# A change to a kernel

A Trainium2 kernel in Tile for eight cores. Each change is traced through the code before it is run; then its result is given, and at the end why.

## The inputs

From the reference program:

~~~python
kernel_name = 'mk_adj_preln_d1_adj_r2_7eca2c'
_drawn_inputs = setup_float32
def setup_float32(seed: int=0):
    np.random.seed(seed)
    _w = jnp.asarray
    def _rec_inputs():
        import jax
        import jax.numpy as jnp
        _gk = jax.random.key(0)
        x = -0.0002928 + 1 * jax.random.normal(jax.random.fold_in(_gk, 1), (8, 1024, 256), jnp.float32)
        _a = jax.random.bernoulli(jax.random.fold_in(_gk, 2), 0.00390625, (1024, 1024))
        _af = _a.astype(jnp.float32)
        adj = _af
        return (x, adj)
    x, adj = _rec_inputs()
    def _L0_gnn_setup():
        import jax, jax.numpy as jnp
        import numpy as np
        B, N, D, H = (4, 1024, 256, 8)
        HD = D // H
        key = jax.random.key(0)
        ks = jax.random.split(key, 10)
        x = jax.random.normal(ks[0], (B, N, D), dtype=jnp.float32)
        adj = (jax.random.uniform(ks[1], (N, N)) < 0.1).astype(jnp.float32)
        s = 1.0 / np.sqrt(D)
        Wq = jax.random.normal(ks[2], (D, D), dtype=jnp.float32) * s
        Wk = jax.random.normal(ks[3], (D, D), dtype=jnp.float32) * s
        Wv = jax.random.normal(ks[4], (D, D), dtype=jnp.float32) * s
        Wo = jax.random.normal(ks[5], (D, D), dtype=jnp.float32) * s
        bq = jnp.zeros((D,), jnp.float32)
        bk = jnp.zeros((D,), jnp.float32)
        bv = jnp.zeros((D,), jnp.float32)
        bo = jnp.zeros((D,), jnp.float32)
        return {'x': x, 'adj': adj, 'Wq': Wq, 'bq': bq, 'Wk': Wk, 'bk': bk, 'Wv': Wv, 'bv': bv, 'Wo': Wo, 'bo': bo}
    _L0_gnn_all = _L0_gnn_setup()
    _L0_gnn_in = {k: v for k, v in _L0_gnn_all.items() if k in ('Wq', 'bq', 'Wk', 'bk', 'Wv', 'bv', 'Wo', 'bo')}
    del _L0_gnn_all
    return {'x': x, 'adj': adj, 'L0_gnn_Wq': _L0_gnn_in['Wq'], 'L0_gnn_bq': _L0_gnn_in['bq'], 'L0_gnn_Wk': _L0_gnn_in['Wk'], 'L0_gnn_bk': _L0_gnn_in['bk'], 'L0_gnn_Wv': _L0_gnn_in['Wv'], 'L0_gnn_bv': _L0_gnn_in['bv'], 'L0_gnn_Wo': _L0_gnn_in['Wo'], 'L0_gnn_bo': _L0_gnn_in['bo']}
def setup_float32(seed=0):
    import zlib
    import numpy as np
    out = dict(_drawn_inputs(seed))
    spreads = {'L0_gnn_bq': (0.0, 0.664),
     'L0_gnn_bk': (0.0, 0.8),
     'L0_gnn_bv': (0.0, 0.1),
     'L0_gnn_bo': (0.0, 0.1)}
    factors = {}
    for name, (base, spread) in spreads.items():
        noise = np.random.default_rng([zlib.crc32(name.encode()), seed]).standard_normal(out[name].shape)
        drawn = base * np.exp(spread * noise) if base else spread * noise
        out[name] = jnp.asarray(drawn.astype(out[name].dtype))
    for name, factor in factors.items():
        out[name] = (out[name] * factor).astype(out[name].dtype)
    return out
def setup_inputs():
    return {k: jnp.asarray(v).astype(jnp.bfloat16) for k, v in setup_float32(0).items()}
~~~

## The kernel

This version passes the check below. Lines that stand in the diff are not repeated here, as marked.

~~~python
import math
import concourse.bass as bass
import concourse.tile as tile
from concourse import mybir
BF = mybir.dt.bfloat16
F32 = mybir.dt.float32
ACT = mybir.ActivationFunctionType
ALU = mybir.AluOpType
AX = mybir.AxisListType
N, D, H, HD = 1024, 256, 8, 32
NT = 8
EPS = 1e-5
# ... lines 13 to 18 stand in the diff
def kernel(tc, ins, outs):
    nc = tc.nc
    out = outs[0]
    with tc.sbuf_pool(name="const", bufs=1) as cp:
        oki, kept = fast(tc, ins, out, cp)
        ok = nc.values_load(oki[:], min_val=0, max_val=1)
        with tc.If(ok == 0):
            fallback(tc, out, *kept)
# ... lines 27 to 40 stand in the diff
        for nm in ("Wq", "Wk", "Wv", "Wo"):
            W[nm] = cp.tile([128, 2, D], BF, name=nm)
        def loadw(eng, nm):
            eng.dma_start(out=W[nm][:], in_=ins["L0_gnn_" + nm].rearrange("(c p) e -> p c e", p=128))
        adjs = cp.tile([128, NT, N], BF, name="adjs")
        av_ = adj.rearrange("(p t) k -> p t k", t=NT)
        bqk = cp.tile([128, 3, 2], BF, name="bqk")
        bo = cp.tile([128, D], BF, name="bo")
        def loadb(eng, j, nm):
            eng.dma_start(out=bqk[:, j, :], in_=ins["L0_gnn_" + nm].rearrange("(c p) -> p c", p=128))
        nc.sync.dma_start(out=xs[:, 0:2, :], in_=xv[:, 0:2, :])
        loadw(nc.scalar, "Wq")
# ... lines 53 to 92 stand in the diff
        st = cp.tile([128, NT, 6], F32, name="st")
        mv = cp.tile([128, NT, 2], F32, name="mv")
# ... lines 95 to 141 stand in the diff
                for kc in range(2):
                    nc.tensor.matmul(
# ... lines 144 to 235 stand in the diff
                    r = 32 * (hp * 2 + j)
                    kt = kt0 + kj
                    nc.tensor.matmul(
                        S[:, j, kj, :], lhsT=KT[r : r + 32, hg, kt * 128 : kt * 128 + 128],
# ... lines 240 to 387 stand in the diff
    with (
        tc.sbuf_pool(name="fb", bufs=1) as fp,
        tc.sbuf_pool(name="fbw", bufs=1) as fw,
        tc.psum_pool(name="fbS", bufs=1) as fS,
        tc.psum_pool(name="fbX", bufs=1) as fX,
    ):
        mine = fp.tile([128, NT, D], BF, name="fmine")
        Qh = fp.tile([HD, H, N], BF, name="Qh")
        Kh = fp.tile([HD, H, N], BF, name="Kh")
        for h in range(H):
            r = 32 * (h % 4)
            nc.sync.dma_start(out=Qh[:, h, :], in_=QT[r : r + 32, h // 4, :])
            nc.sync.dma_start(out=Kh[:, h, :], in_=KT[r : r + 32, h // 4, :])
        with tc.For_i(0, NT) as t:
            madd = fw.tile([128, NT, 128], F32, name="madd")
            nc.vector.tensor_scalar(
                madd[:], adjs[:, bass.ds(t, 1), :].rearrange("q o (p t) -> q (o t) p", t=NT), 1.0, 1e9,
                ALU.subtract, ALU.mult,
            )
            on = fw.tile([128, D], BF, name="fon")
            for h in range(H):
                S = fS.tile([128, N], F32, name="fS")
                for c in range(2):
                    nc.tensor.matmul(
                        S[:, c * 512 : c * 512 + 512], lhsT=Qh[:, h, bass.ds(t * 128, 128)],
                        rhs=Kh[:, h, c * 512 : c * 512 + 512], start=True, stop=True,
                    )
                sm = fw.tile([128, N], F32, name="fsm")
                nc.vector.scalar_tensor_tensor(
                    sm[:], S[:], SCALE, madd[:].rearrange("q t p -> q (t p)"), ALU.mult, ALU.add
                )
                mx = fw.tile([128, 1], F32, name="fmx")
                nc.vector.reduce_max(mx[:], sm[:], axis=AX.X)
                nc.vector.tensor_scalar_mul(mx[:], mx[:], -1.0)
                P = fw.tile([128, N], BF, name="fP")
                den = fw.tile([128, 1], F32, name="fden")
                nc.scalar.activation(P[:], sm[:], ACT.Exp, bias=mx[:], accum_out=den[:])
                nc.vector.reciprocal(den[:], den[:])
                pt = fX.tile([128, NT, 128], BF, name="fpt")
                for kt in range(NT):
                    nc.tensor.transpose(pt[:, kt, :], P[:, kt * 128 : kt * 128 + 128], ident[:])
                PT = fw.tile([128, NT, 128], BF, name="fPT")
                nc.vector.tensor_copy(PT[:], pt[:])
                o = fX.tile([128, HD], F32, name="fo")
                for kt in range(NT):
                    nc.tensor.matmul(
                        o[:], lhsT=PT[:, kt, :], rhs=V[:, kt, h, 0:HD], start=kt == 0, stop=kt == NT - 1
                    )
                nc.vector.tensor_scalar_mul(on[:, h * HD : h * HD + HD], o[:], den[:])
            po = fX.tile([128, 2, 128], BF, name="fpo")
            for hg in range(2):
                nc.tensor.transpose(po[:, hg, :], on[:, hg * 128 : hg * 128 + 128], ident[:])
            oT = fw.tile([128, 2, 128], BF, name="foT")
            nc.vector.tensor_copy(oT[:], po[:])
            pr = fX.tile([128, D], F32, name="fpr")
            for hg in range(2):
                nc.tensor.matmul(pr[:], lhsT=oT[:, hg, :], rhs=Wo[:, hg, :], start=hg == 0, stop=hg == 1)
            nc.vector.tensor_tensor(
                mine[:, bass.ds(t, 1), :].rearrange("q o d -> q (o d)"), pr[:],
                xr[:, bass.ds(t, 1), :].rearrange("q o d -> q (o d)"), ALU.add,
            )
        every = fp.tile([128, 8, NT, D], BF, name="fevery")
        with tc.collective(replica_groups=[list(range(8))], shared_outs=[every[:]], sems=1) as cc:
            inc = cc.remote_dma_broadcast_einops(
                every[:], mine[:], remote_sem=cc.sems[0], repeat="R p t d -> S p R t d"
            )
            cc.wait_inc(cc.sems[0], inc, acquire=[every[:]])
        nc.sync.dma_start(out=out.rearrange("r (p t) d -> p r t d", t=NT), in_=every[:])
~~~

## The check

Each version is built for the chip and then run in the instruction-level simulator with its race detector on. The run must end, and the outputs must be finite and agree with the reference within bounds. A version can fail by a data race, a semaphore race, a deadlock, NaN or inf, wrong values, a read of memory that it has not written, or a refusal by the build. The simulator fills memory that was never written with NaN and refuses most reads of bytes that still belong to an earlier tile. Tile gives a tile its slot at its first write; tiles of one tag take their slots in the order in which the code first writes them, while other ready work may be reordered; a deadlock over slots is found when the kernel is built.

## Change 1, to the kernel above

~~~diff
--- before.py
+++ after.py
@@ -13,6 +13,8 @@
 SCALE = 1.0 / math.sqrt(HD)
 CHUNKS = [(0, 2), (2, 2), (4, 2), (6, 1), (7, 1)]
 VW = HD + 1
+GROUPS = [(0, 1), (2,), (3,), (4,)]
+EBUFS = 8
 SAFE = 30.0
 def input_shard_spec():
     return {"x": (("core_a", "core_b", "hbm"), None, None)}
@@ -27,14 +29,17 @@
 def fast(tc, ins, out, cp):
     nc = tc.nc
     x, adj = ins["x"], ins["adj"]
+    engines = {
+        mybir.EngineType.PE, mybir.EngineType.DVE, mybir.EngineType.Activation, mybir.EngineType.Pool,
+    }
     with (
-        tc.sbuf_pool(name="work", bufs=4) as wp,
+        tc.sbuf_pool(name="work", bufs=2) as wp,
+        tc.sbuf_pool(name="escore", bufs=EBUFS) as ep,
         tc.psum_pool(name="psS", bufs=2) as psS,
         tc.psum_pool(name="psX", bufs=2) as psX,
         tc.psum_pool(name="psA", bufs=1) as psA,
-        tc.manual_schedule(engines={mybir.EngineType.PE, mybir.EngineType.DVE, mybir.EngineType.Activation}),
+        tc.manual_schedule(engines=engines),
     ):
-        nc.scalar.preload_act_table_set("natural_log_exp_and_others")
         xs = cp.tile([128, NT, D], BF, name="xs")
         xv = x[0].rearrange("(p t) d -> p t d", t=NT)
         W = {}
@@ -53,40 +58,37 @@
         nc.sync.dma_start(out=xs[:, 2:4, :], in_=xv[:, 2:4, :])
         loadb(nc.scalar, 0, "bq")
         loadw(nc.sync, "Wk")
+        loadb(nc.scalar, 1, "bk")
+        nc.scalar.preload_act_table_set("natural_log_exp_and_others")
+        nc.sync.dma_start(out=adjs[:, 0:2, :], in_=av_[:, 0:2, :])
         nc.sync.dma_start(out=xs[:, 4:8, :], in_=xv[:, 4:8, :])
-        loadb(nc.scalar, 1, "bk")
-        nc.sync.dma_start(out=adjs[:, 0:2, :], in_=av_[:, 0:2, :])
         loadw(nc.sync, "Wv")
         nc.sync.dma_start(out=adjs[:, 2:4, :], in_=av_[:, 2:4, :])
-        nc.sync.dma_start(out=adjs[:, 4:6, :], in_=av_[:, 4:6, :])
-        nc.sync.dma_start(out=adjs[:, 6:8, :], in_=av_[:, 6:8, :])
+        nc.sync.dma_start(out=adjs[:, 4:8, :], in_=av_[:, 4:8, :])
         loadw(nc.sync, "Wo")
         loadb(nc.sync, 2, "bv")
         nc.sync.dma_start(out=bo[:], in_=ins["L0_gnn_bo"][:].partition_broadcast(128))
         ident = cp.tile([128, 128], BF, name="ident")
         onesf = cp.tile([128, 128], BF, name="onesf")
-        epst = cp.tile([128, 1], F32, name="epst")
-        nc.gpsimd.memset(epst[:], EPS)
+        onesn = cp.tile([128, 128], BF, name="onesn")
         nc.gpsimd.memset(onesf[:], 1.0)
         nc.gpsimd.affine_select(
             out=ident[:], in_=onesf[:], pattern=[[-1, 128]], compare_op=ALU.is_equal,
             fill=0.0, base=0, channel_multiplier=1,
         )
+        expo = cp.tile([128, 2], F32, name="expo")
+        nc.gpsimd.memset(expo[:], -0.5)
+        bqk32 = cp.tile([128, 3, 2], F32, name="bqk32")
+        nc.gpsimd.tensor_copy(bqk32[:, 0], bqk[:, 0])
+        nc.gpsimd.tensor_copy(bqk32[:, 1], bqk[:, 1])
         V = cp.tile([128, NT, H, VW], BF, name="V")
         nc.gpsimd.memset(V[:, :, :, HD : HD + 1], 1.0)
-        headsum = cp.tile([128, 4, 4], BF, name="headsum")
-        nc.gpsimd.memset(headsum[:], 0.0)
-        for h in range(4):
-            nc.gpsimd.memset(headsum[32 * h : 32 * h + 32, :, h : h + 1], 1.0)
-        hsum2 = cp.tile([128, 2, 8], BF, name="hsum2")
-        nc.gpsimd.memset(hsum2[:], 0.0)
-        for g in range(2):
-            nc.gpsimd.tensor_copy(hsum2[:, g, 4 * g : 4 * g + 4], headsum[:, 0, :])
-        V8 = cp.tile([128, H, VW], BF, name="V8")
-        nc.gpsimd.memset(V8[:, :, HD : HD + 1], 1.0 / 128)
-        bqk32 = cp.tile([128, 3, 2], F32, name="bqk32")
-        nc.gpsimd.tensor_copy(bqk32[:, 0:2], bqk[:, 0:2])
-        nc.gpsimd.tensor_copy(bqk32[:, 2], bqk[:, 2])
+        nc.gpsimd.memset(onesn[:], 1.0 / N)
+        hsum = cp.tile([128, 2, 8], BF, name="hsum")
+        nc.gpsimd.memset(hsum[:], 0.0)
+        for h in range(H):
+            r = 32 * (h % 4)
+            nc.gpsimd.memset(hsum[r : r + 32, h // 4, h : h + 1], 1.0)
         hT = cp.tile([128, 2, N], BF, name="hT")
         QT = cp.tile([128, 2, N], BF, name="QT")
         KT = cp.tile([128, 2, N], BF, name="KT")
@@ -95,47 +97,55 @@
         rstd = cp.tile([128, NT], F32, name="rstd")
         hn = cp.tile([128, NT, D], BF, name="hn")
         AT = cp.tile([128, NT, N], BF, name="AT")
-        empty = cp.tile([128, N], BF, name="empty")
+        lone = cp.tile([128, NT], F32, name="lone")
+        diag = cp.tile([128, NT, 128], BF, name="diag")
         xr = cp.tile([128, NT, D], F32, name="xr")
-        Vs = cp.tile([128, D], F32, name="Vs")
-        def stats(p):
+        Vm = cp.tile([128, H * VW], BF, name="Vm")
+        def stats(p, t):
+            nc.vector.bn_stats(st[:, t, :], xs[:, t, :])
+        def aggr(p):
             sl = slice(2 * p, 2 * p + 2)
             for t in (2 * p, 2 * p + 1):
-                nc.vector.bn_stats(st[:, t, :], xs[:, t, :])
-            for t in (2 * p, 2 * p + 1):
                 nc.vector.bn_aggr(mv[:, t, :], st[:, t, :])
-            nc.scalar.activation(rstd[:, sl], mv[:, sl, 1], ACT.Ln, bias=epst[:])
-            nc.scalar.activation(rstd[:, sl], rstd[:, sl], ACT.Exp, scale=-0.5)
-        pts = {}
-        def normed(p):
-            pts[p] = psX.tile([128, 2, 256], BF, name="pt", tag="x")
-            for t in (2 * p, 2 * p + 1):
+            nc.gpsimd.tensor_scalar(rstd[:, sl], mv[:, sl, 1], EPS, None, ALU.add)
+            nc.gpsimd.tensor_tensor(rstd[:, sl], rstd[:, sl], expo[:], ALU.pow)
+        def norm(t, eng):
+            if eng == "v":
                 nc.vector.tensor_scalar(
                     hn[:, t, :], xs[:, t, :], mv[:, t, 0:1], rstd[:, t : t + 1], ALU.subtract, ALU.mult
                 )
-                for kc in range(2):
-                    nc.tensor.transpose(
-                        pts[p][:, kc, (t % 2) * 128 : (t % 2) * 128 + 128],
-                        hn[:, t, kc * 128 : kc * 128 + 128], ident[:],
-                    )
+            else:
+                c = wp.tile([128, D], F32, name="cent")
+                nc.gpsimd.tensor_tensor(c[:], xs[:, t, :], mv[:, t, 0:1].to_broadcast([128, D]), ALU.subtract)
+                nc.gpsimd.tensor_tensor(hn[:, t, :], c[:], rstd[:, t : t + 1].to_broadcast([128, D]), ALU.mult)
+        pts = {}
+        have_at, have_v = set(), set()
+        def flip(p, t):
+            if t == 2 * p:
+                pts[p] = psX.tile([128, 2, 256], BF, name="pt", tag="x")
+            for kc in range(2):
+                nc.tensor.transpose(
+                    pts[p][:, kc, (t % 2) * 128 : (t % 2) * 128 + 128],
+                    hn[:, t, kc * 128 : kc * 128 + 128], ident[:],
+                )
         def relu(p):
             nc.vector.tensor_scalar_max(hT[:, :, p * 256 : p * 256 + 256], pts.pop(p)[:], 0.0)
-        def proj(p, nm, hgs, eng):
+        def proj(p, what, eng):
             cs = slice(p * 256, p * 256 + 256)
-            dst, b = (QT, 0) if nm == "Wq" else (KT, 1)
-            ps = psX.tile([128, len(hgs), 256], F32, name="ps_p", tag="x")
-            for j, hg in enumerate(hgs):
+            ps = psX.tile([128, len(what), 256], F32, name="ps_p", tag="x")
+            for j, (nm, hg) in enumerate(what):
                 for kc in range(2):
                     nc.tensor.matmul(
                         ps[:, j, :], lhsT=W[nm][:, kc, hg * 128 : hg * 128 + 128],
                         rhs=hT[:, kc, cs], start=kc == 0, stop=kc == 1,
                     )
-            for j, hg in enumerate(hgs):
+            for j, (nm, hg) in enumerate(what):
+                dst, b = (QT, 0) if nm == "Wq" else (KT, 1)
                 if eng[j] == "v":
                     nc.vector.tensor_scalar_add(dst[:, hg, cs], ps[:, j, :], bqk32[:, b, hg : hg + 1])
                 else:
                     nc.scalar.activation(dst[:, hg, cs], ps[:, j, :], ACT.Identity, bias=bqk32[:, b, hg : hg + 1])
-        def projv(p, eng):
+        def projv(p):
             psv = psX.tile([128, 2, D], F32, name="ps_v", tag="x")
             for j in range(2):
                 t = 2 * p + j
@@ -144,92 +154,103 @@
                         psv[:, j, :], lhsT=hT[:, kc, t * 128 : t * 128 + 128], rhs=W["Wv"][:, kc, :],
                         start=kc == 0, stop=kc == 1,
                     )
+            have_v.add(p)
             o = V[:, 2 * p : 2 * p + 2, :, 0:HD].rearrange("p t h d -> p (t h) d")
-            i = psv[:].rearrange("p t (h d) -> p (t h) d", d=HD)
-            if eng == "v":
-                nc.vector.tensor_copy(o, i)
-            else:
-                nc.scalar.copy(o, i)
-        def adj_t(t):
-            pa = psX.tile([128, NT, 128], BF, name="pa", tag="x")
-            for kt in range(NT):
-                nc.tensor.transpose(pa[:, kt, :], adjs[:, t, bass.ds(kt, 128, step=NT)], ident[:])
-            nc.vector.tensor_copy(AT[:, :, t * 128 : t * 128 + 128], pa[:])
+            nc.vector.tensor_copy(o, psv[:].rearrange("p t (h d) -> p (t h) d", d=HD))
+        def adj_t(t, half):
+            ks = range(4 * half, 4 * half + 4)
+            pa = psX.tile([128, 4, 128], BF, name="pa", tag="x")
+            for kt in ks:
+                nc.tensor.transpose(pa[:, kt - ks[0], :], adjs[:, t, bass.ds(kt, 128, step=NT)], ident[:])
+            have_at.add((t, half))
+            nc.vector.tensor_copy(AT[:, ks[0] : ks[0] + 4, t * 128 : t * 128 + 128], pa[:])
         def degree(t0, nt):
-            qs = slice(t0 * 128, (t0 + nt) * 128)
-            ps = psX.tile([128, nt * 128], F32, name="ps_deg", tag="x")
-            for kt in range(NT):
-                nc.tensor.matmul(ps[:], lhsT=onesf[:], rhs=AT[:, kt, qs], start=kt == 0, stop=kt == NT - 1)
-            nc.vector.tensor_single_scalar(empty[:, qs], ps[:], 0.0, ALU.is_equal)
-        def mean_v():
-            vv = Vs[:].rearrange("p (h d) -> p h d", d=HD)
-            nc.gpsimd.tensor_tensor(vv, V[:, 0, :, 0:HD], V[:, 1, :, 0:HD], ALU.add)
-            for t in range(2, NT):
-                nc.gpsimd.tensor_tensor(vv, vv, V[:, t, :, 0:HD], ALU.add)
-            nc.gpsimd.tensor_scalar(V8[:, :, 0:HD], vv, 1.0 / N, None, ALU.mult)
+            ps = psX.tile([128, nt], F32, name="ps_deg", tag="x")
+            for j in range(nt):
+                q0 = (t0 + j) * 128
+                for kt in range(NT):
+                    nc.tensor.matmul(
+                        ps[:, j : j + 1], lhsT=AT[:, kt, q0 : q0 + 128], rhs=onesf[:, 0:1],
+                        start=kt == 0, stop=kt == NT - 1,
+                    )
+            nc.vector.tensor_single_scalar(lone[:, t0 : t0 + nt], ps[:], 0.0, ALU.is_equal)
+            for t in range(t0, t0 + nt):
+                nc.gpsimd.tensor_tensor(
+                    diag[:, t, :], ident[:], lone[:, t : t + 1].to_broadcast([128, 128]), ALU.mult
+                )
+        mean_ps = []
+        def mean_v(part):
+            if part == 0:
+                mean_ps.append(psX.tile([128, H * VW], F32, name="ps_m", tag="x"))
+            for t in range(4 * part, 4 * part + 4):
+                nc.tensor.matmul(
+                    mean_ps[0][:], lhsT=onesn[:], rhs=V[:, t].rearrange("p h d -> p (h d)"),
+                    start=t == 0, stop=t == NT - 1,
+                )
+            if part == 1:
+                nc.vector.tensor_copy(Vm[:], mean_ps[0][:])
         cb = cp.tile([128, D], F32, name="cb")
         def out_bias():
+            nc.gpsimd.tensor_copy(bqk32[:, 2], bqk[:, 2])
             bvb = cp.tile([128, 2, 128], BF, name="bvb")
             for c in range(2):
-                nc.gpsimd.tensor_scalar(bvb[:, c, :], onesf[:], bqk32[:, 2, c : c + 1], None, ALU.mult)
+                nc.vector.tensor_scalar_mul(bvb[:, c, :], onesf[:], bqk32[:, 2, c : c + 1])
             psc = psX.tile([128, D], F32, name="psc", tag="x")
             for c in range(2):
                 nc.tensor.matmul(psc[:], lhsT=bvb[:, c, :], rhs=W["Wo"][:, c, :], start=c == 0, stop=c == 1)
             nc.vector.tensor_tensor(cb[:], psc[:], bo[:], ALU.add)
-        def residual(t0, nt):
-            for t in range(t0, t0 + nt):
-                nc.gpsimd.tensor_tensor(xr[:, t, :], xs[:, t, :], cb[:], ALU.add)
+        def residual(t):
+            nc.gpsimd.tensor_tensor(xr[:, t, :], xs[:, t, :], cb[:], ALU.add)
         sqr = cp.tile([128, 2, 2, N], BF, name="sqr")
         nrm = cp.tile([8, 2, 2], F32, name="nrm")
-        bnd = cp.tile([8, 3], F32, name="bnd")
+        bnd = cp.tile([8, 2], F32, name="bnd")
         bndb = cp.tile([8, 1], BF, name="bndb")
         okm = cp.tile([1, 1], F32, name="okm")
         okall = cp.tile([1, 8], F32, name="okall")
         okf = cp.tile([1, 1], F32, name="okf")
         oki = cp.tile([1, 1], mybir.dt.int32, name="oki")
-        def guard_sq(i, hg):
+        def guard_sq(i, hg, half):
             src = (QT, KT)[i]
-            nc.gpsimd.tensor_tensor(sqr[:, i, hg], src[:, hg], src[:, hg], ALU.mult)
+            sl = slice(half * 512, half * 512 + 512)
+            nc.gpsimd.tensor_tensor(sqr[:, i, hg, sl], src[:, hg, sl], src[:, hg, sl], ALU.mult)
         def guard_sum(i, half):
             ps = psX.tile([8, 512], F32, name="ps_g", tag="x")
             for hg in range(2):
                 nc.tensor.matmul(
-                    ps[:], lhsT=hsum2[:, hg, :], rhs=sqr[:, i, hg, half * 512 : half * 512 + 512],
+                    ps[:], lhsT=hsum[:, hg, :], rhs=sqr[:, i, hg, half * 512 : half * 512 + 512],
                     start=hg == 0, stop=hg == 1,
                 )
             nc.vector.reduce_max(nrm[:, i, half : half + 1], ps[:], axis=AX.X)
-        def guard_flag():
-            nc.vector.tensor_tensor(bnd[:, 0:2], nrm[:, :, 0], nrm[:, :, 1], ALU.max)
+        def guard_bound():
+            nc.vector.tensor_tensor(bnd[:], nrm[:, :, 0], nrm[:, :, 1], ALU.max)
             nc.vector.tensor_tensor(bndb[:], bnd[:, 0:1], bnd[:, 1:2], ALU.mult)
             ps = psX.tile([1, 8], F32, name="ps_b", tag="x")
             nc.tensor.matmul(ps[:], lhsT=bndb[:], rhs=ident[0:8, 0:8], start=True, stop=True)
             nc.vector.reduce_max(okm[:], ps[:], axis=AX.X)
-        def guard_share():
-            with tc.collective(replica_groups=[list(range(8))], shared_outs=[okall[:]], sems=1) as cc:
-                inc = cc.remote_dma_broadcast_einops(
-                    okall[:], okm[:], remote_sem=cc.sems[0], repeat="R p f -> S p (R f)"
-                )
-                cc.wait_inc(cc.sems[0], inc, acquire=[okall[:]])
+        def guard_flag():
             nc.vector.tensor_single_scalar(okall[:], okall[:], (SAFE / SCALE) ** 2, ALU.is_le)
             nc.vector.tensor_reduce(okf[:], okall[:], axis=AX.X, op=ALU.min)
             nc.vector.tensor_copy(oki[:], okf[:])
         steps = []
-        first, end = [], []
         for ci, (t0, nt) in enumerate(CHUNKS):
-            first.append(len(steps))
-            for kt0 in range(0, NT, 4 // nt):
-                for hg in range(2):
-                    steps.append((ci, t0, nt, hg, kt0))
-            end.append(len(steps) - 1)
-        K = len(steps)
-        LAG = 2
-        accs, Es, Ps = {}, {}, {}
-        def scores(k, hp):
+            kts = range(0, NT, 4 // nt)
+            if ci == 0:
+                steps += [(ci, t0, nt, hg, kt0) for kt0 in kts for hg in range(2)]
+            else:
+                steps += [(ci, t0, nt, hg, kt0) for hg in range(2) for kt0 in kts]
+        U = 2 * len(steps)
+        ufirst = [2 * next(k for k, s in enumerate(steps) if s[0] == c) for c in range(len(CHUNKS))]
+        left = {}
+        for s in steps:
+            left[s[0], s[3]] = left.get((s[0], s[3]), 0) + 2
+        accs, Es = {}, {}
+        def scores(u):
+            k, hp = divmod(u, 2)
             ci, t0, nt, hg, kt0 = steps[k]
             ktn, nq = 4 // nt, nt * 128
             qs = slice(t0 * 128, t0 * 128 + nq)
             if hp == 0:
-                Es[k] = wp.tile([128, 4, ktn, nq], BF, name="E")
+                Es[k] = ep.tile([128, 4, ktn, nq], BF, name="E")
             S = psS.tile([128, 2, ktn, nq], F32, name="S", tag="s")
             for kj in range(ktn):
                 for j in range(2):
@@ -240,148 +261,218 @@
                         rhs=QT[r : r + 32, hg, qs], start=True, stop=True, tile_position=(r, 0),
                     )
             nc.scalar.activation(Es[k][:, 2 * hp : 2 * hp + 2], S[:], ACT.Exp, scale=SCALE)
-        def masked(k):
+        def masked(u):
+            k, hp = divmod(u, 2)
             ci, t0, nt, hg, kt0 = steps[k]
             ktn, nq = 4 // nt, nt * 128
-            qs = slice(t0 * 128, t0 * 128 + nq)
-            E = Es.pop(k)
-            P = Ps[k] = wp.tile([128, 4, ktn, nq], BF, name="P")
-            am = AT[:, kt0 : kt0 + ktn, qs]
-            h0 = 0
-            if k < K - 3:
-                nc.gpsimd.tensor_tensor(P[:, 0], E[:, 0], am, ALU.mult)
-                h0 = 1
-            for a, b in ((h0, 2), (2, 4)):
-                nc.vector.tensor_tensor(
-                    P[:, a:b], E[:, a:b], am.unsqueeze(1).to_broadcast([128, b - a, ktn, nq]), ALU.mult
-                )
-        def attend(k):
+            E = Es[k]
+            am = AT[:, kt0 : kt0 + ktn, t0 * 128 : t0 * 128 + nq]
+            a, b = 2 * hp, 2 * hp + 2
+            if hp == 0 and u < U - 6:
+                nc.gpsimd.tensor_tensor(E[:, 0], E[:, 0], am, ALU.mult)
+                a = 1
+            nc.vector.tensor_tensor(
+                E[:, a:b], E[:, a:b], am.unsqueeze(1).to_broadcast([128, b - a, ktn, nq]), ALU.mult
+            )
+            return 335 if b - a == 1 else 602
+        def attend(u):
+            k, hp = divmod(u, 2)
             ci, t0, nt, hg, kt0 = steps[k]
-            if k == first[ci]:
-                accs[ci] = psA.tile([128, 2, 512], F32, name="acc", tag="a")
-            acc, P = accs[ci], Ps.pop(k)
-            for i in (1, 2, 3, 0):
-                h = hg * 4 + i
+            new = (ci, hg) not in accs
+            if new:
+                accs[ci, hg] = psA.tile([128, 512], F32, name=f"acc{hg}")
+            acc = accs[ci, hg]
+            for i in (2 * hp + 1, 2 * hp):
                 for kj in range(4 // nt):
                     for q in range(nt):
+                        o = q * 4 * VW + i * VW
                         nc.tensor.matmul(
-                            acc[:, q, h * VW : h * VW + VW], lhsT=P[:, i, kj, q * 128 : q * 128 + 128],
-                            rhs=V[:, kt0 + kj, h, :], start=(kt0 + kj == 0 and h == 1), stop=False,
-                            skip_group_check=True,
+                            acc[:, o : o + VW], lhsT=Es[k][:, i, kj, q * 128 : q * 128 + 128],
+                            rhs=V[:, kt0 + kj, hg * 4 + i, :], start=new, stop=False, skip_group_check=True,
                         )
-        ons, pos = {}, {}
-        def finish1(ci):
+                        new = False
+            if hp == 1:
+                Es.pop(k)
+            left[ci, hg] -= 1
+            return left[ci, hg] == 0
+        ons, oTs, mines = {}, {}, {}
+        def finish1(ci, hg):
             t0, nt = CHUNKS[ci]
-            acc = accs.pop(ci)
+            acc = accs.pop((ci, hg))
             for q in range(nt):
                 nc.tensor.matmul(
-                    acc[:, q, 0 : H * VW], lhsT=empty[:, (t0 + q) * 128 : (t0 + q) * 128 + 128],
-                    rhs=V8[:].rearrange("p h d -> p (h d)"), start=False, stop=True, skip_group_check=True,
-                )
-            a4 = acc[:, 0:nt, 0 : H * VW].rearrange("p q (h d) -> p q h d", d=VW)
-            rec = wp.tile([128, nt, H], F32, name="rec")
+                    acc[:, q * 4 * VW : (q + 1) * 4 * VW], lhsT=diag[:, t0 + q, :],
+                    rhs=Vm[:, hg * 4 * VW : (hg + 1) * 4 * VW], start=False, stop=True, skip_group_check=True,
+                )
+            a4 = acc[:, 0 : nt * 4 * VW].rearrange("p (q h d) -> p q h d", q=nt, d=VW)
+            rec = wp.tile([128, nt, 4], F32, name="rec")
             nc.vector.reciprocal(rec[:], a4[:, :, :, HD])
-            on = ons[ci] = wp.tile([128, nt, H, HD], BF, name="on")
+            on = ons[ci, hg] = wp.tile([128, nt, 4, HD], BF, name=f"on{hg}")
             nc.vector.tensor_tensor(
-                on[:], a4[:, :, :, 0:HD], rec[:].unsqueeze(3).to_broadcast([128, nt, H, HD]), ALU.mult
+                on[:], a4[:, :, :, 0:HD], rec[:].unsqueeze(3).to_broadcast([128, nt, 4, HD]), ALU.mult
             )
-        def finish2(ci):
+        def finish2(ci, hg):
             t0, nt = CHUNKS[ci]
-            on = ons.pop(ci)
-            pt = psX.tile([128, 2, nt * 128], BF, name="ptO", tag="x")
+            on = ons.pop((ci, hg))
+            pt = psX.tile([128, nt * 128], BF, name="ptO", tag="x")
             for q in range(nt):
-                for hg in range(2):
-                    nc.tensor.transpose(
-                        pt[:, hg, q * 128 : q * 128 + 128],
-                        on[:, q, hg * 4 : hg * 4 + 4, :].rearrange("p h d -> p (h d)"), ident[:],
-                    )
-            oT = ons[ci] = wp.tile([128, 2, nt * 128], BF, name="oT")
+                nc.tensor.transpose(
+                    pt[:, q * 128 : q * 128 + 128], on[:, q].rearrange("p h d -> p (h d)"), ident[:]
+                )
+            oT = oTs[ci, hg] = wp.tile([128, nt * 128], BF, name=f"oT{hg}")
             nc.vector.tensor_copy(oT[:], pt[:])
-        def finish3(ci):
+        group_of = {ci: g for g, cs in enumerate(GROUPS) for ci in cs}
+        def finish3(ci, q):
             t0, nt = CHUNKS[ci]
-            oT = ons.pop(ci)
-            po = psX.tile([128, nt, D], F32, name="po", tag="x")
-            for q in range(nt):
-                for hg in range(2):
-                    nc.tensor.matmul(
-                        po[:, q, :], lhsT=oT[:, hg, q * 128 : q * 128 + 128], rhs=W["Wo"][:, hg, :],
-                        start=hg == 0, stop=hg == 1,
-                    )
-            mine = cp.tile([128, nt, D], BF, name=f"mine{ci}")
-            every = cp.tile([128, 8, nt, D], BF, name=f"every{ci}")
-            nc.vector.tensor_tensor(mine[:], po[:], xr[:, t0 : t0 + nt, :], ALU.add)
-            with tc.collective(replica_groups=[list(range(8))], shared_outs=[every[:]], sems=1) as cc:
+            g = group_of[ci]
+            g0 = CHUNKS[GROUPS[g][0]][0]
+            gn = sum(CHUNKS[c][1] for c in GROUPS[g])
+            if g not in mines:
+                mines[g] = cp.tile([128, gn, D], BF, name=f"mine{g}")
+            po = psX.tile([128, D], F32, name="po", tag="x")
+            for hg in range(2):
+                nc.tensor.matmul(
+                    po[:], lhsT=oTs[ci, hg][:, q * 128 : q * 128 + 128], rhs=W["Wo"][:, hg, :],
+                    start=hg == 0, stop=hg == 1,
+                )
+            t = t0 + q
+            nc.vector.tensor_tensor(mines[g][:, t - g0, :], po[:], xr[:, t, :], ALU.add)
+        def share(g):
+            g0 = CHUNKS[GROUPS[g][0]][0]
+            mine = mines[g]
+            gn = mine.shape[1]
+            every = cp.tile([128, 8, gn, D], BF, name=f"every{g}")
+            flag = [okall[:]] if g == 0 else []
+            with tc.collective(replica_groups=[list(range(8))], shared_outs=[every[:]] + flag, sems=1) as cc:
                 inc = cc.remote_dma_broadcast_einops(
                     every[:], mine[:], remote_sem=cc.sems[0], repeat="R p t d -> S p R t d"
                 )
-                cc.wait_inc(cc.sems[0], inc, acquire=[every[:]])
+                if flag:
+                    inc += cc.remote_dma_broadcast_einops(
+                        okall[:], okm[:], remote_sem=cc.sems[0], repeat="R p f -> S p (R f)"
+                    )
+                cc.wait_inc(cc.sems[0], inc, acquire=[every[:]] + flag)
             ov = out.rearrange("r (p t) d -> p r t d", t=NT)
-            nc.sync.dma_start(out=ov[:, :, t0 : t0 + nt, :], in_=every[:])
-        extra = {}
-        def at(k, f, *a):
-            extra.setdefault(k, []).append((f, a))
-        at(0, proj, 0, "Wq", (1,), "v")
-        at(0, proj, 0, "Wk", (1,), "s")
-        at(0, normed, 1)
-        at(0, adj_t, 0)
-        at(0, relu, 1)
-        at(0, proj, 1, "Wk", (0, 1), "sv")
-        at(0, adj_t, 1)
-        at(0, projv, 0, "v")
-        for p in (1, 2, 3):
-            if p < 3:
-                at(2 * p - 1, normed, p + 1)
-                at(2 * p - 1, relu, p + 1)
-                at(2 * p, proj, p + 1, "Wk", (0, 1), "sv")
-            at(2 * p, projv, p, "s")
-        at(6, degree, 0, 2)
-        at(7, mean_v)
-        at(7, out_bias)
-        at(7, residual, 0, 2)
-        for ci in range(1, len(CHUNKS)):
+            nc.sync.dma_start(out=ov[:, :, g0 : g0 + gn, :], in_=every[:])
+        stats(0, 0)
+        stats(0, 1)
+        aggr(0)
+        for t in (0, 1):
+            norm(t, "v")
+            flip(0, t)
+        stats(1, 2)
+        relu(0)
+        stats(1, 3)
+        proj(0, (("Wq", 0), ("Wk", 0)), "vs")
+        aggr(1)
+        queue = []
+        def at(slot, due, pe, dve, f, *a):
+            queue.append((slot, due, pe, dve, f, a))
+        kk = (("Wk", 0), ("Wk", 1))
+        qq = (("Wq", 0), ("Wq", 1))
+        at(0, 1, 850, 660, proj, 0, (("Wq", 1), ("Wk", 1)), "vv")
+        at(0, 9, 0, 510, lambda: (norm(2, "v"), norm(3, "v")))
+        at(1, 9, 430, 330, lambda: (flip(1, 2), flip(1, 3), relu(1)))
+        at(2, 3, 850, 660, proj, 1, kk, "vv")
+        at(2, 9, 0, 900, lambda: (stats(2, 4), stats(2, 5), aggr(2), norm(4, "p"), norm(5, "p")))
+        at(3, 9, 430, 330, adj_t, 0, 0)
+        at(3, 9, 430, 330, adj_t, 0, 1)
+        at(4, 9, 0, 900, lambda: (stats(3, 6), stats(3, 7), aggr(3), norm(6, "p"), norm(7, "p")))
+        at(4, 9, 430, 330, lambda: (flip(2, 4), flip(2, 5), relu(2)))
+        at(5, 7, 850, 660, proj, 2, kk, "vv")
+        at(6, 9, 430, 330, adj_t, 1, 0)
+        at(6, 9, 430, 330, adj_t, 1, 1)
+        at(8, 11, 430, 330, lambda: (flip(3, 6), flip(3, 7), relu(3)))
+        at(9, 11, 850, 660, proj, 3, kk, "vv")
+        for p in range(4):
+            at(10 + p, 99, 850, 600, projv, p)
+        at(12, 15, 850, 660, proj, 1, qq, "vv")
+        at(16, 99, 430, 330, adj_t, 2, 0)
+        at(16, 99, 430, 330, adj_t, 2, 1)
+        at(17, 20, 450, 80, degree, 0, 2)
+        at(17, 99, 430, 330, adj_t, 3, 0)
+        at(17, 99, 430, 330, adj_t, 3, 1)
+        for j in range(2):
+            at(18, 20, 850, 300 * j, mean_v, j)
+        at(20, 99, 430, 500, out_bias)
+        for t in range(0, 2):
+            at(21, 99, 0, 0, residual, t)
+        for p in (2, 3):
+            at(22, ufirst[p] - 1, 850, 660, proj, p, qq, "vv")
+        for hg in range(2):
+            for half in range(2):
+                at(23, 99, 0, 0, guard_sq, 1, hg, half)
+        at(24, 99, 450, 80, degree, 2, 2)
+        for ci in range(2, len(CHUNKS)):
             t0, nt = CHUNKS[ci]
-            e = end[ci - 1]
-            if t0 % 2 == 0:
-                at(e - 1, proj, t0 // 2, "Wq", (0, 1), "vv")
+            s0 = ufirst[ci]
             for t in range(t0, t0 + nt):
-                at(e, adj_t, t)
-            at(first[ci] + 1, residual, t0, nt)
-            at(end[ci] - 1, degree, t0, nt)
+                for half in range(2):
+                    at(s0 - 5 * nt, s0 + 1, 430, 330, adj_t, t, half)
+            at(s0, s0 + 6, 230 * nt, 80, degree, t0, nt)
+        for t in range(2, 8):
+            at(28 + 3 * t, 99, 0, 0, residual, t)
         for hg in range(2):
-            at(9 + hg, guard_sq, 1, hg)
-            at(24 + hg, guard_sq, 0, hg)
+            for half in range(2):
+                at(26 + 2 * hg + half, 99, 0, 0, guard_sq, 0, hg, half)
         for half in range(2):
-            at(12 + half, guard_sum, 1, half)
-            at(27 + half, guard_sum, 0, half)
-        at(29, guard_flag)
-        at(30, guard_share)
-        for ci in range(len(CHUNKS) - 1):
-            at(end[ci] + LAG, finish1, ci)
-            at(end[ci] + LAG + 1, finish2, ci)
-            at(end[ci] + LAG + 2, finish3, ci)
-        stats(0)
-        stats(1)
-        normed(0)
-        stats(2)
-        relu(0)
-        proj(0, "Wq", (0,), "v")
-        proj(0, "Wk", (0,), "s")
-        stats(3)
-        for k in range(K + LAG):
-            if k < K:
-                scores(k, 0)
-            if k >= LAG:
-                attend(k - LAG)
-            if k < K:
-                scores(k, 1)
-            for f, a in extra.get(k, ()):
-                f(*a)
-            if k < K:
-                masked(k)
-        last = len(CHUNKS) - 1
-        finish1(last)
-        finish2(last)
-        finish3(last)
+            at(28 + half, 99, 850, 540, guard_sum, 1, half)
+            at(31 + half, 99, 850, 540, guard_sum, 0, half)
+        at(34, 99, 50, 300, guard_bound)
+        queue.sort(key=lambda e: e[0])
+        todo = []
+        masks, attends = [], []
+        shared = set()
+        u = 0
+        while u < U or masks or attends or queue or todo:
+            if u < U:
+                scores(u)
+                masks.append(u)
+            pe, dve = 500, 900
+            first = True
+            if u >= U:
+                pe = dve = 10**9
+            for src in (todo, queue):
+                while src and (
+                    (src[0][0] <= u and (first or (pe >= src[0][2] and dve >= src[0][3])))
+                    or any(e[1] <= u for e in src)
+                ):
+                    _, _, p, d, f, a = src.pop(0)
+                    f(*a)
+                    pe -= p
+                    dve -= d
+                    first = False
+            while masks and (masks[0] <= u - 2 or u >= U):
+                _, t0, nt, _, _ = steps[masks[0] // 2]
+                if not all((t, h) in have_at for t in range(t0, t0 + nt) for h in range(2)):
+                    break
+                cost = 335 if masks[0] % 2 == 0 else 602
+                if dve < cost // 2 and u - masks[0] < 2 * EBUFS - 4:
+                    break
+                j = masks.pop(0)
+                dve -= masked(j)
+                attends.append((u + 2, j))
+            while attends and (attends[0][0] <= u or u >= U):
+                if max(steps[attends[0][1] // 2][4] + 1, 1) // 2 not in have_v:
+                    break
+                if pe < 120 and u - attends[0][1] < 2 * EBUFS - 3:
+                    break
+                _, j = attends.pop(0)
+                pe -= 250
+                if attend(j):
+                    ci, hg = steps[j // 2][0], steps[j // 2][3]
+                    finish1(ci, hg)
+                    dve -= 450
+                    todo.append((u + 1, 999, 210, 200, finish2, (ci, hg)))
+                    if hg == 1:
+                        for q in range(CHUNKS[ci][1]):
+                            todo.append((u + 2, 999, 430, 335, finish3, (ci, q)))
+                        g = group_of[ci]
+                        if ci == GROUPS[g][-1]:
+                            todo.append((u + 3, 999, 0, 0, share, (g,)))
+                            if g == 0:
+                                todo.append((u + 8, 999, 0, 230, guard_flag, ()))
+            u += 1
     return oki, (adjs, QT, KT, V, xr, W["Wo"], ident)
 def fallback(tc, out, adjs, QT, KT, V, xr, Wo, ident):
     nc = tc.nc
~~~

### Trace

1. Hunks in order.
- Constants: `GROUPS`, `EBUFS = 8`.
- Pools: `work` to 2 buffers, new `escore` with 8, Pool added to `manual_schedule`.
- Loads reordered. New tiles `onesn`, `expo`, `hsum`; `epst`, `headsum`, `hsum2`, `V8` removed.
- Norm: rstd by Pool `pow`; `norm`, `flip`, `proj(what)` rewritten; `adj_t` in halves.
- Empty rows: `lone`, `diag`, `Vm` replace `empty`, `Vs`, `V8`.
- Guard: halves; `okall` is shared inside `share(0)`.
- Attention: masking in place in `E`; `acc0`/`acc1`; finish per (ci, hg); one output collective per group.
- Driver: a budgeted queue replaces the `extra` table.

2. PSUM space. `S` is 2*512 fp32 = 4 KiB, two banks, two buffers: 4 banks. The largest tile of tag `x` is 2 KiB (`ps_p`, `ps_v`), two buffers: 2. `acc0` and `acc1` are 2 KiB each with one buffer: 2. The total is 8, which is exactly what exists. `ps_m` is 264 fp32 = 1056 bytes and fits one bank. In SBUF, E is 4*512*2 = 4 KiB by 8 = 32 KiB, while the old E and P together took 32 KiB.

3. New operands. `rstd ** expo` on Pool takes SBUF fp32 [128,2] inputs; -0.5 is written first by `memset(expo[:], -0.5)`. The Trainium skill does not say whether Pool takes `pow`; nothing printed refuses it. All other Pool operands (`c`, `diag`, `sqr` and `xr` among them) are SBUF, so the rule against Pool in PSUM holds. `bqk32[:, 2]` is written in `out_bias` before its reader.

4. Accumulation. Does `start=new` clear another head's sums? By the PSUM page of the Trainium skill, a first matmul clears a whole bank by quadrant, and later flag-free matmuls overwrite where bits are clear. `acc{hg}` owns its bank and only the first matmul of (ci, hg) has start, since `new = False` follows at once. Columns q*132+i*33 reach at most 264. In `degree`, column j=1 starts only after j=0 is complete; bits are cleared, data is not. Sound.

5. Empty rows. `ps[:, j]` gives the degree per query on partitions, so `lone[q,t]` is 1 for an empty row. lhsT=`diag` adds lone[q]*Vm[q]. `Vm` comes from lhsT 1/1024 over 8 tiles; its ones column becomes 1024/1024 = 1, so the denominator is 1 and the row is the mean of V. Values agree with the former intent.

6. The main question is whether the driver emits each writer before its reader. Chunks start at u = 0, 16, 32, 48, 56; U = 64. Head trips, budget 500/900:
- u=0 proj 0; u=1 norm 2,3 and flip 1; u=2 proj 1 Wk; u=3 stats 4,5; u=4, 5 adj_t 0; u=6 stats 6,7; u=7 flip 2 and proj 2 (due 7); u=8, 9 adj_t 1; u=10 flip 3; u=11 proj 3.
- Scores needs hg1 at u=2, keys 256+ at u=4, 512+ at u=8, 768+ at u=12. Each is emitted earlier.
- u=12, 13, 14: projv 0, 1, 2; u=15: proj 1 Wq (due 15), before scores(16); u=16: projv 3.

7. E slots. Step 8 takes step 0's slot at u=16, so attend(1) must be emitted by u=15, or the Scalar stream waits on a later PE instruction. masked(0) is emitted at u=9, masked(1) at 10. attend(0) is held by `have_v` until projv 0 at 12, then forced at 13 by lag 13; attend(1) is forced at 14. attend(3) is emitted at 17 against scores(18); attend(5) at 19 against scores(20); attend(9) at 23 against scores(24). In general a mask is forced at lag 12 and its attend at lag 14 or less, which gives u=2k+15 against a need at 2k+16. Closed with one trip to spare.

8. Does `finish1(0, 0)` read `diag` and `Vm` before they are written? degree(0,2) goes out at u=19. At u=20 the due value 20 forces adj_t 3, mean_v(0) and mean_v(1) back to back. attend(13), which calls finish1(0,0), comes at u=27. Written before read. No other tile of tag `x` falls between the two mean_v parts, so that slot cannot lock.

9. Does `finish3(0, q)` read `xr` early? out_bias and residual 0, 1 are emitted at u=21; finish3(0,0) at u=31. Residual 2, 3 go out at 40, before attend(31).

10. Does `share(0)` read `okm` early? Here guard_bound has slot 34 and due 99, so its own due value does not force it. Proj 2 and 3 Wq go at 22, 23; adj_t 4, 5 at 24–27; the K squares at 28; Q squares 26–28 at 29. Sums: (1,0) at 33, last Q square at 34, (1,1) at 35, (0,0) at 36, degree(4,2) at 38, (0,1) at 39. guard_bound follows residual 2 at u=40. masked(31) is emitted at 38, so attend(31) cannot precede 40 and share needs +3. At u=40 the queue loop stands before the attends. Closed, by about three trips at least.

11. Late chunks. degree(6,1) is due 54 and attend(51) cannot precede 55; degree(7,1) is due 62 and attend(59) cannot precede 63 through the +2 delay. adj_t 6 and 7 are due 49 and 57; the `have_at` test holds masks otherwise. proj 3 Wq at 23 precedes scores(48).

12. Tail. At u=64 all attends flush, so finish1 for chunks 3 and 4 may run together: two `on0` and two `on1` buffers. Chunk 2's `finish2` must be earlier: attend(47) is forced by about 61, and the todo head pops every trip from 62, so its slots are released. `guard_flag` blocks the todo head for only a few trips.

13. In-place masking. Pool writes E[:,0], DVE E[:,1] and E[:,2:4]; ScalarE's halves were written first, and attend reads after both. Tile orders these by region.

14. Collective. Two broadcasts raise one semaphore, but `inc +=` makes the wait the full sum, and both outputs are acquired. `guard_flag` changes `okall` only at a later todo entry. `every{g}` is distinct per group.

15. Forecast: no fault was followed to an end. The riskiest new access is `okm` in `share(0)`, closed by the emission at u=40; next come the E slots, closed by the lag-12 and lag-13 forcing. What remains open is Pool `pow` and unseen builder checks. A pass is expected.

Verdict before the run: it passes the check (chance of passing: 83 in 100).

### Result

The version passed the check.

## Why change 1 passed

A near version read memory that it had not written, or went out of bounds:

~~~text
concourse.bass_interp.WorkerFailure: Worker process crashed during simulation: 1 (exit code 1), 2 (exit code 1), 3 (exit code 1), 4 (exit code 1), 5 (exit code 1), 6 (exit code 1), 7 (exit code 1), 8 (exit code 1)
Worker 1 raised RuntimeError: Attempt to read data for sbuf tensor KT_162 (id: 23) accessed memory that's uninitialized
(The other workers' errors are in this exception's `raised`, and on stderr.)
~~~

From that version to this one (the hunks that bear on the fault; 7 others are left out):

~~~diff
--- before.py
+++ after.py
@@ -365,39 +367,41 @@
         aggr(1)
         queue = []
-        def at(slot, pe, dve, f, *a):
-            queue.append((slot, pe, dve, f, a))
-        at(0, 850, 660, proj, 0, (("Wq", 1), ("Wk", 1)), "vv")
-        at(0, 0, 510, lambda: (norm(2, "v"), norm(3, "v")))
-        at(1, 430, 330, lambda: (flip(1, 2), flip(1, 3), relu(1)))
-        at(2, 850, 660, proj, 1, (("Wk", 0), ("Wk", 1)), "vv")
-        at(2, 0, 900, lambda: (stats(2, 4), stats(2, 5), aggr(2), norm(4, "p"), norm(5, "p")))
-        at(3, 430, 330, adj_t, 0, 0)
-        at(3, 430, 330, adj_t, 0, 1)
-        at(4, 0, 900, lambda: (stats(3, 6), stats(3, 7), aggr(3), norm(6, "p"), norm(7, "p")))
-        at(4, 430, 330, lambda: (flip(2, 4), flip(2, 5), relu(2)))
-        at(5, 850, 660, proj, 2, (("Wk", 0), ("Wk", 1)), "vv")
-        at(6, 430, 330, adj_t, 1, 0)
-        at(6, 430, 330, adj_t, 1, 1)
-        at(8, 430, 330, lambda: (flip(3, 6), flip(3, 7), relu(3)))
-        at(9, 850, 660, proj, 3, (("Wk", 0), ("Wk", 1)), "vv")
+        def at(slot, due, pe, dve, f, *a):
+            queue.append((slot, due, pe, dve, f, a))
+        kk = (("Wk", 0), ("Wk", 1))
+        qq = (("Wq", 0), ("Wq", 1))
+        at(0, 1, 850, 660, proj, 0, (("Wq", 1), ("Wk", 1)), "vv")
+        at(0, 9, 0, 510, lambda: (norm(2, "v"), norm(3, "v")))
+        at(1, 9, 430, 330, lambda: (flip(1, 2), flip(1, 3), relu(1)))
+        at(2, 3, 850, 660, proj, 1, kk, "vv")
+        at(2, 9, 0, 900, lambda: (stats(2, 4), stats(2, 5), aggr(2), norm(4, "p"), norm(5, "p")))
+        at(3, 9, 430, 330, adj_t, 0, 0)
+        at(3, 9, 430, 330, adj_t, 0, 1)
+        at(4, 9, 0, 900, lambda: (stats(3, 6), stats(3, 7), aggr(3), norm(6, "p"), norm(7, "p")))
+        at(4, 9, 430, 330, lambda: (flip(2, 4), flip(2, 5), relu(2)))
+        at(5, 7, 850, 660, proj, 2, kk, "vv")
+        at(6, 9, 430, 330, adj_t, 1, 0)
+        at(6, 9, 430, 330, adj_t, 1, 1)
+        at(8, 11, 430, 330, lambda: (flip(3, 6), flip(3, 7), relu(3)))
+        at(9, 11, 850, 660, proj, 3, kk, "vv")
         for p in range(4):
-            at(10 + p, 850, 600, projv, p)
-        at(12, 850, 660, proj, 1, (("Wq", 0), ("Wq", 1)), "vv")
-        at(16, 430, 330, adj_t, 2, 0)
-        at(16, 430, 330, adj_t, 2, 1)
-        at(17, 450, 80, degree, 0, 2)
-        at(17, 430, 330, adj_t, 3, 0)
-        at(17, 430, 330, adj_t, 3, 1)
+            at(10 + p, 99, 850, 600, projv, p)
+        at(12, 15, 850, 660, proj, 1, qq, "vv")
+        at(16, 99, 430, 330, adj_t, 2, 0)
+        at(16, 99, 430, 330, adj_t, 2, 1)
+        at(17, 20, 450, 80, degree, 0, 2)
+        at(17, 99, 430, 330, adj_t, 3, 0)
+        at(17, 99, 430, 330, adj_t, 3, 1)
         for j in range(2):
-            at(18, 850, 300 * j, mean_v, j)
-        at(20, 430, 500, out_bias)
+            at(18, 20, 850, 300 * j, mean_v, j)
+        at(20, 99, 430, 500, out_bias)
         for t in range(0, 2):
-            at(21, 0, 0, residual, t)
+            at(21, 99, 0, 0, residual, t)
         for p in (2, 3):
-            at(22, 850, 660, proj, p, (("Wq", 0), ("Wq", 1)), "vv")
+            at(22, ufirst[p] - 1, 850, 660, proj, p, qq, "vv")
         for hg in range(2):
             for half in range(2):
-                at(23, 0, 0, guard_sq, 1, hg, half)
-        at(24, 450, 80, degree, 2, 2)
+                at(23, 99, 0, 0, guard_sq, 1, hg, half)
+        at(24, 99, 450, 80, degree, 2, 2)
         for ci in range(2, len(CHUNKS)):
             t0, nt = CHUNKS[ci]
@@ -430,12 +434,17 @@
                 pe = dve = 10**9
             for src in (todo, queue):
-                while src and src[0][0] <= u and (first or (pe >= src[0][1] and dve >= src[0][2])):
-                    _, p, d, f, a = src.pop(0)
+                while src and (
+                    (src[0][0] <= u and (first or (pe >= src[0][2] and dve >= src[0][3])))
+                    or any(e[1] <= u for e in src)
+                ):
+                    _, _, p, d, f, a = src.pop(0)
                     f(*a)
                     pe -= p
                     dve -= d
                     first = False
-            at_ready = u >= MASK0
-            while at_ready and masks and (masks[0] <= u - 2 or u >= U):
+            while masks and (masks[0] <= u - 2 or u >= U):
+                _, t0, nt, _, _ = steps[masks[0] // 2]
+                if not all((t, h) in have_at for t in range(t0, t0 + nt) for h in range(2)):
+                    break
                 cost = 335 if masks[0] % 2 == 0 else 602
                 if dve < cost // 2 and u - masks[0] < 2 * EBUFS - 4:
~~~

The weakest place was KT. Each trip emits `scores(u)` before anything from the queue, so every `proj` must be emitted in an earlier trip than the scores that read its keys. At u=8, step 4 has `kt0` = 4, so it reads KT columns from 512, written by `proj, 2, kk`.

At u=7 `flip(2, 4)`, `flip(2, 5)` and `relu(2)` go first and leave pe at 500 - 430 = 70, below the 850 that this `proj` asks. Its due value 7 and `or any(e[1] <= u for e in src)` force it out in the same trip. `proj, 3, kk`, due 11, then needs no forcing: it goes out at u=11 as the first entry of its trip, before `scores(12)`.

The near version had only the slot and the budget. There `proj` 2 slips to u=8 and is emitted after `scores(8)`. That fits "Attempt to read data for sbuf tensor KT_162 ... uninitialized". The message names the tensor but not the slice or the reader, so columns 512 and up are likely. `proj` 3 would have slipped too, to u=12 behind `scores(12)`; no run shows that.

The rule comes from the code and the message: a read emitted before the first writer of its bytes finds memory that nothing has filled.

The trace in hindsight. The forecast was right. Step 6 decided it, with "flip 2 and proj 2 (due 7)" at u=7 and keys 512+ at u=8. Three details are false. Step 10, "the K squares at 28": after adj_t 5's last half at u=27, pe is 70 and the squares cost 0, so all four go out at 27; u=28 holds finish2(0,0). Step 13, "Pool writes E[:,0]": `u < U - 6` excludes units 58, 60 and 62, where VectorE writes `E[:, 0:2]`. Step 7, "Closed with one trip to spare": `scores(u)` stands first in its trip, so 2k+15 is the last trip that emits the attend before the scores that take its slot, and attend(3) at 17 uses it; against step 7's own need at 2k+16 no trip is to spare. None of the three changes an order that matters. Step 3 left Pool `pow` open; the pass settles that the build and the simulator take it, nothing about the chip. Step 12's "about 61" holds as a bound: 47 + 14.

To carry over. Where a Python budget queue decides emission order, compute for each deferred writer the trip in which it is emitted and compare it with its first reader's trip, noting which is emitted first within a trip. A start slot alone sets no deadline.
